# A change to a kernel

A Trainium2 kernel in raw Bass. Each change is traced through the code before it is run; then its result is given, and at the end why.

## The inputs

From the reference program:

~~~python
kernel_name = 'mk_decoder_postln_d1_seqx_r8_88cdb5'
~~~

The reference program's inputs, by name, type and shape:

~~~text
x: float32 [8, 256, 128]
ctx_1024: float32 [8, 512, 128]
L0_attn_ln_gamma: float32 [128]
L0_attn_ln_beta: float32 [128]
L0_attn_w_qkv: float32 [128, 3072]
L0_attn_w_out: float32 [1024, 128]
L0_attn_log_temp: float32 [1]
L0_xattn_Wq: float32 [128, 128]
L0_xattn_bq: float32 [128]
L0_xattn_Wk: float32 [128, 128]
L0_xattn_bk: float32 [128]
L0_xattn_Wv: float32 [128, 128]
L0_xattn_bv: float32 [128]
L0_xattn_ln_gamma: float32 [128]
L0_xattn_ln_beta: float32 [128]
L0_ffn_W1: float32 [512, 128]
L0_ffn_b1: float32 [512]
L0_ffn_W2: float32 [128, 512]
L0_ffn_b2: float32 [128]
~~~

## The kernel

This version passes the check below. Parts that the changes do not touch are left out, as marked.

~~~python
from contextlib import ExitStack
import numpy as np
import concourse.bass as bass
from concourse import mybir
F32, BF16 = mybir.dt.float32, mybir.dt.bfloat16
I16, U16, I32 = mybir.dt.int16, mybir.dt.uint16, mybir.dt.int32
ALU = mybir.AluOpType
ACT = mybir.ActivationFunctionType
AX = mybir.AxisListType
P = 128
B, N, D = 8, 256, 128
S = 512
HEADS, DH = 16, 64
INNER = HEADS * DH
TOK = B * N
TILES = TOK // P
OFFSET = 129.0
GROUPS = HEADS // 4
UNIT = 1024
BANK = 512
HID = 512
HC = HID // P
XHEADS = 16
XDH = D // XHEADS
EPS = 1e-5
TINY = 1e-8
STAGES = 4
KB = 512
FLOOR = -0.5 + 2.0 ** -16
GROW = float(np.nextafter(np.float32(127.25 / 127), np.float32(0)))
FINE = 2.0 ** 14
def head_of(g, pos):
    return 4 * g + 2 * (pos % 2) + pos // 2
def decoder_layer(nc, x, ctx_in, at_g, at_b, w_qkv, w_out, log_temp, x_wq, x_bq, x_wk, x_bk, x_wv,
# ... lines 35 to 37 left out
    with ctx:
        ctx.enter_context(nc.allow_non_contiguous_dma(reason="small vectors"))
        mem = ctx.enter_context(nc.sbuf_tensor("mem", [P, 200 * KB], BF16))
        def at(kb, shape, dt):
            n = int(np.prod(shape)) * (2 if dt in (F32, I32) else 1)
            start = int(kb * KB)
            v = mem[:, start:start + n]
            if dt != BF16:
                v = v.bitcast(dt)
            if len(shape) > 1:
                names = "abcd"[:len(shape)]
                v = v.rearrange(f"p ({' '.join(names)}) -> p {' '.join(names)}",
                                **{c: s for c, s in zip(names[1:], shape[1:])})
            return v
        def sb(name, shape, dt=F32):
            return ctx.enter_context(nc.sbuf_tensor(name, shape, dt))
        ps = ctx.enter_context(nc.psum_tensor("ps", [P, 8, BANK], F32))
        def sem(name):
            if name not in sems:
                sems[name] = ctx.enter_context(nc.semaphore(name))
            return sems[name]
# ... lines 59 to 75 left out
        w1_n = at(12, [HC, D], BF16)
        w2_n = at(13, [HID], BF16)
# ... lines 78 to 83 left out
        a1 = at(132, [B, D], F32)
        cs_T = at(136, [1, D], F32)[0:B]
        r2 = at(137, [1, D], F32)[0:B]
        bkv = at(138, [2, D], F32)[0:B]
        bv_sel = at(140, [B, D], F32)[0:B]
        bk_sel = at(144, [B, D], F32)[0:B]
        cs_sel = at(148, [B, B], F32)
        ctx_sum = at(150, [B, D], F32)
        xw_T = at(157.5, [2, D], F32)
# ... lines 93 to 115 left out
        def o_pair(bb, u):
            return o_fv[:, bb, u // 2, (u % 2) * UNIT:(u % 2 + 1) * UNIT]
# ... lines 118 to 141 left out
        ident_b = sb("ident_b", [P, P], BF16)
        ones_b = sb("ones_b", [3, P], BF16)
        w1T = sb("w1T", [P, HID], BF16)
        w2T = sb("w2T", [P, HC, D], BF16)
        fold1 = sb("fold1", [P, 8, P], I16)
        fold2 = fold1[:, :, 0:DH]
        diag = fold1[:].bitcast(F32).rearrange("p (k x) n -> p k (x n)", x=2)
# ... lines 149 to 185 left out
        def col(name):
            names.setdefault(name, len(names))
            assert len(names) <= 64
            return c[:, names[name]:names[name] + 1]
        block = ctx.enter_context(nc.Block())
        QKV_UNITS = 12
        QKV_MAX_DVE = (3, 7, 11)
        QKV_CODE_DVE = (2, 5, 8, 11)
        DOT_UNITS = 8
        DOT_MAX_DVE = (3, 7)
        QKV_MAX_RING = 4
        QKV_RING = 3
        DOT_RING = 4
        def rank(u, mine):
            return sum(1 for k in range(u + 1) if k in mine)
        def split(n, dve):
            return [u for u in range(n) if u not in dve], list(dve)
        @block.sync
        def _(sp):
# ... lines 205 to 212 left out
            def stage_group(phase, grp, slot):
                sp.wait_ge(sem(f"dots_{phase}_unit"), 2 * grp + 2)
                sp.dma_start(stage[:, slot], qk_g[:, grp]).then_inc(sem(f"staged_{phase}{slot}"), 16)
# ... lines 216 to 223 left out
            def transpose_group(grp, slot):
                sp.wait_ge(sem("fine"), 2 * grp + 6)
                sp.dma_start_transpose(
                    t_g[:, grp], fine_ring[:, slot].rearrange("p c n -> p (c n)").bitcast(BF16),
                ).then_inc(sem(f"transposed{slot}"), 16)
            sp.wait_ge(sem("xm_whole"), 1)
            sp.dma_start(m_dram, xm).then_inc(sem("xm_saved"), 16)
            sp.wait_ge(sem("dots_max_unit"), B * DOT_UNITS + 2 * STAGES)
            for s in range(STAGES):
                stage_group("codes", s, s)
# ... lines 234 to 241 left out
            def stage_v(b, h):
                sp.wait_ge(sem("av_group"), b * 4 + 12)
                sp.dma_start(v_stage[:, h], v_b[:, b]).then_inc(sem(f"v_staged{h}"), 16)
            for s in range(2):
                transpose_group(B * GROUPS - STAGES + s, s % 2)
            sp.wait_ge(sem("dots_codes_unit"), B * DOT_UNITS + 2 * STAGES)
            sp.dma_start(w_out_again, w_out.rearrange("(j p) d -> p j d", p=P)).then_inc(sem("w_out_again"), 16)
            sp.wait_ge(sem("exp_done"), B * DOT_UNITS + 4)
            for h in range(2):
                stage_v(h, h)
# ... lines 252 to 270 left out
        def _(pool):
            pl = nc.gpsimd
            count = [0]
            def link(ins):
                ins.then_inc(sem("pool_chain"), 1)
                count[0] += 1
                pool.wait_ge(sem("pool_chain"), count[0])
# ... lines 278 to 291 left out
            pl.memset(s512[:], float(S))
            pl.tensor_scalar(ident_b[:], ident[:], 1.0, 0.0, ALU.mult, ALU.add).then_inc(sem("consts"), 1)
            pl.memset(run_max, 0.0).then_inc(sem("run_max_zero"), 1)
            link(pl.memset(cs_sel, 0.0))
# ... lines 296 to 326 left out
            pl.tensor_tensor(xm, xm, ident[:].rearrange("p (o d) -> p o d", o=1).to_broadcast((P, B, D)),
                             ALU.add).then_inc(sem("xm_whole"), 1)
            pool.wait_ge(sem("xbv_ready"), 1)
            rest = xbv_col
            for k in range(3):
# ... lines 332 to 355 left out
            for slot in range(2):
                pool.wait_ge(sem(f"transposed{slot}"), 16 + 16 * B * GROUPS // 2)
            with pool.Fori(0, B // 2) as bb:
                for h in range(2):
# ... lines 360 to 367 left out
            def x1_beta(q):
                pool.wait_ge(sem("x1_part"), q + 1)
                pl.tensor_tensor(x1b[:, 4 * q:4 * q + 4], x1[:, 4 * q:4 * q + 4],
                                 gb_x[:, 1:2].to_broadcast((P, 4, D)), ALU.add).then_inc(sem("x1b_ready"), 1)
            def gamma_n2(q):
                pool.wait_ge(sem("n2_ready"), q + 1)
                pl.tensor_tensor(t1[:, 4 * q:4 * q + 4], t2[:, 4 * q:4 * q + 4],
                                 gb_x[:, 0:1].to_broadcast((P, 4, D)), ALU.mult).then_inc(sem("n2_scaled"), 1)
            def x2_b2(q):
                pool.wait_ge(sem("x2_ready"), q + 1)
                pl.tensor_tensor(x2b[:, 4 * q:4 * q + 4], x2[:, 4 * q:4 * q + 4],
                                 b2_b.to_broadcast((P, 4, D)), ALU.add).then_inc(sem("x2b_ready"), 1)
# ... lines 380 to 388 left out
        def _(pe):
            te = nc.tensor
            def mm(o_, l_, r_, start=True, stop=True):
                return te.matmul(o_, l_, r_, start=start, stop=stop)
            n_across = [0]
            def across(bank, src, n):
                n_across[0] += 1
                pe.wait_ge(sem("diagonals"), n_across[0])
                for k in range(0, n, 4):
                    m = min(4, n - k)
                    last = mm(ps[:, bank + k // 4, 0:m * P],
                              ones[:], src[:, k:k + m].rearrange("p k n -> p (k n)"))
                last.then_inc(sem("across"), 1)
            pe.wait_ge(sem("consts"), 1)
            across(7, diag6, 2)
# ... lines 404 to 417 left out
            last.then_inc(sem("gram_ps"), 1)
            pe.wait_ge(sem("xw_T"), 1)
            across(6, diag6[:, 2:6], 4)
            across(7, diag, 1)
            pe.wait_ge(sem("gram_ready"), 1)
            pe.wait_ge(sem("ctx_sum"), 1)
            for b in range(B):
                last = mm(ps[0:B, 4, 0:D], cs_sel[:, b], ctx_sum[:, b], b == 0, b == B - 1)
            last.then_inc(sem("cs_ps"), 1)
            pe.wait_ge(sem("cs_T"), 1)
            te.transpose(ps[:, 5, 0:B], cs_T[:, 0], ident[0:B, 0:B]).then_inc(sem("cs_T_ps"), 1)
            pe.wait_ge(sem("hT_ready"), 2)
            for half in range(2):
                mm(ps[:, half, :], cs_T[:, 0], bv_sel[:, 4 * half:4 * half + 4].rearrange("p b d -> p (b d)"),
                   True, False)
                for b in range(4 * half, 4 * half + 4):
                    last = mm(ps[:, half, (b % 4) * P:(b % 4 + 1) * P], gram[:, b], xw_T[:, 1], False, b % 4 == 3)
            last.then_inc(sem("a1_ps"), 1)
            pe.wait_ge(sem("cs_col"), 1)
            mm(ps[0:B, 4, 0:D], cs_col[:], xw_T[:, 1], True, False)
            mm(ps[0:B, 4, 0:D], s512[:], bkv[0:1, 1], False, True).then_inc(sem("r2_ps"), 1)
            w5 = w_codes.rearrange("p (s g j c) -> p s g j c", s=3, g=GROUPS, j=2)
            w_v = w_codes[:, 2 * INNER:3 * INNER]
            hT_t = hT_codes.rearrange("p (g k n) -> p g k n", g=GROUPS, k=4)
            def qkv_unit(gi, u, slot):
                for k in range(2):
                    if u < 8:
                        jj, kind, half = u // 4, (u // 2) % 2, u % 2
                        tok = half * UNIT + k * BANK
                        last = mm(ps[:, 2 * slot + k, :], w5[:, kind, gi, jj], hT_codes[:, tok:tok + BANK])
                    else:
                        last = mm(ps[:, 2 * slot + k, :], hT_t[:, gi, u - 8], w_v[:, k * BANK:(k + 1) * BANK])
                return last
            def free_slot(i, u, n, ring, dve, act_sem, dve_sem):
                acts, dves = split(n, dve)
                old = u - ring
                back = 1 if old < 0 else 0
                old %= n
                if old in dves:
                    pe.wait_ge(sem(dve_sem), (i + 1 - back) * len(dves) + rank(old, dves))
                else:
                    pe.wait_ge(sem(act_sem), (i + 1 - back) * len(acts) + rank(old, acts))
            pe.wait_ge(sem("a1_ready"), 1)
            pe.wait_ge(sem("r2_ready"), 1)
            pe.wait_ge(sem("w_codes"), 1)
            pe.wait_ge(sem("hT_codes"), 1)
            pe.wait_ge(sem("h_scale"), 1)
            with pe.Fori(0, GROUPS) as gi:
                for u in range(QKV_UNITS):
                    free_slot(gi, u, QKV_UNITS, QKV_MAX_RING, QKV_MAX_DVE, "qkv_max_act", "qkv_max_dve")
                    qkv_unit(gi, u, u % QKV_MAX_RING).then_inc(sem("qkv_max_unit"), 1)
            free_slot(GROUPS - 1, QKV_UNITS - 1 + QKV_MAX_RING, QKV_UNITS, QKV_MAX_RING, QKV_MAX_DVE,
                      "qkv_max_act", "qkv_max_dve")
            for half in range(2):
                mm(ps[:, 6 + half, :], xw_T[:, 0], a1[:, 4 * half:4 * half + 4].rearrange("p b d -> p (b d)"),
                   True, False)
                for b in range(4 * half, 4 * half + 4):
                    last = mm(ps[:, 6 + half, (b % 4) * P:(b % 4 + 1) * P], bk_sel[:, b], r2[:, 0],
                              False, b % 4 == 3)
            last.then_inc(sem("kv_ps"), 1)
            pe.sem_inc(sem("dots_max_unit"), 2 * STAGES)
            across(5, diag, 1)
            with pe.Fori(0, GROUPS) as gi:
                for u in range(QKV_UNITS):
                    free_slot(gi, u, QKV_UNITS, QKV_RING, QKV_CODE_DVE, "qkv_code_act", "qkv_code_dve")
                    qkv_unit(gi, u, u % QKV_RING).then_inc(sem("qkv_code_unit"), 1)
            pe.wait_ge(sem("kv_ready"), 2)
            pe.wait_ge(sem("xbq_loaded"), 16)
            for u in range(QKV_UNITS - 2, QKV_UNITS):
                free_slot(GROUPS - 1, u + QKV_RING, QKV_UNITS, QKV_RING, QKV_CODE_DVE,
                          "qkv_code_act", "qkv_code_dve")
            for half in range(2):
                rhs = kvm[:, 4 * half:4 * half + 4].rearrange("p b d -> p (b d)")
                mm(ps[:, 6 + half, :], xw_n[:, 0], rhs)
            for b in range(B):
                last = mm(ps[:, 5, b:b + 1], kvm[:, b], xbq_col[:])
            last.then_inc(sem("xm_ps"), 1)
            pe.wait_ge(sem("mlp_codes"), 1)
            b3 = ps[:, 3].bitcast(BF16).rearrange("p (k n) -> p k n", n=P)
            for k in range(HC):
                te.transpose(b3[:, k], w1_n[:, k], ident_b[:])
            for k in range(HC):
                last = te.transpose(b3[:, 4 + k], w2_n[:, k * P:(k + 1) * P], ident_b[:])
            last.then_inc(sem("mlp_T_ps"), 1)
            def dots_unit(u, slot):
                cq, st = u % 2, stage[:, u // 2]
                for pos in (0, 2, 1, 3):
                    part = slice(DH * (pos // 2), DH * (pos // 2) + DH)
                    last = mm(ps[:, 2 * slot + pos // 2, (pos % 2) * N:(pos % 2 + 1) * N],
                              st[part, pos % 2, cq * P:(cq + 1) * P], st[part, 2 + pos % 2, :])
                return last
            pe.wait_ge(sem("mlp_T"), 1)
            with pe.Fori(0, B) as b:
                for u in range(DOT_UNITS):
                    if u % 2 == 0:
                        pe.wait_ge(sem(f"staged_max{u // 2}"), b * 16 + 16)
                    free_slot(b, u, DOT_UNITS, DOT_RING, DOT_MAX_DVE, "dots_max_act", "dots_max_dve")
                    dots_unit(u, u % DOT_RING).then_inc(sem("dots_max_unit"), 1)
            pe.wait_ge(sem("xbv_parts"), 1)
            free_slot(B - 1, DOT_UNITS - 1 + DOT_RING, DOT_UNITS, DOT_RING, DOT_MAX_DVE,
                      "dots_max_act", "dots_max_dve")
            te.transpose(ps[0:3 * B, 6, 0:D], xbv_parts[:].rearrange("p k b -> p (k b)"), ident[:])\
                .then_inc(sem("xbv_T_ps"), 1)
            pe.sem_inc(sem("dots_codes_unit"), 2 * STAGES)
            pe.sem_inc(sem("av_group"), 16)
            pe.sem_inc(sem("y_ready_u"), 3)
            across(7, diag, 1)
            with pe.Fori(0, B) as b:
                for u in range(DOT_UNITS):
                    if u % 2 == 0:
                        pe.wait_ge(sem(f"staged_codes{u // 2}"), b * 16 + 16)
                    pe.wait_ge(sem("y_ready_u"), b * DOT_UNITS + u + 1)
                    dots_unit(u, u % DOT_RING).then_inc(sem("dots_codes_unit"), 1)
            across(0, diag, 1)
            pe.wait_ge(sem("attn_scale"), 1)
            with pe.Fori(0, B // 2) as bb:
                for h in range(2):
                    pe.wait_ge(sem("v_sum"), bb * 2 + h + 1)
                    for g in range(GROUPS):
                        slot = 2 * h + g // 2
                        if g % 2 == 0:
# ... lines 539 to 541 left out
                        for pj in range(2):
                            pair = 2 * g + pj
                            mm(ps[:, 2 * slot + g % 2, pj * N:(pj + 1) * N],
                               v_sum[:, h, pair * P:(pair + 1) * P], minus, True, False)
                            for odd in range(2):
                                pos = 2 * odd + pj
                                hd = head_of(g, pos)
                                for mc in range(2):
                                    last = mm(ps[DH * odd:DH * odd + DH, 2 * slot + g % 2, pj * N:(pj + 1) * N],
                                              v_stage[:, h, mc, hd * DH:(hd + 1) * DH],
                                              tc_[:, :, pos, mc, :], False, mc == 1)
                        last.then_inc(sem("av_group"), 1)
            across(0, diag, 1)
            pe.wait_ge(sem("o_scale"), 1)
            for b in range(B):
                pe.wait_ge(sem("o_codes_odd" if b % 2 else "o_codes"), b // 2 + 1)
                for cq in range(2):
                    t = 2 * b + cq
                    for j in range(8):
                        last = mm(ps[:, t // 4, (t % 4) * P:(t % 4 + 1) * P],
                                  o_codes[:, b, 2, j, cq * P:(cq + 1) * P], w_out_codes[:, j], j == 0, j == 7)
                if b % 2 == 1:
                    last.then_inc(sem("proj_bank"), 1)
            across(4, diag, 1)
            def transpose_x1(q):
                pe.wait_ge(sem("x1_part"), q + 1)
                for t in range(4 * q, 4 * q + 4):
                    last = te.transpose(ps[:, 4 + t // 4, (t % 4) * P:(t % 4 + 1) * P], x1[:, t], ident[:])
                last.then_inc(sem("x1T_ps"), 1)
            def cross_attention(q):
                pe.wait_ge(sem("x1T_ready"), q + 1)
                rows = xbv_again[:, 2 * q:2 * q + 2].rearrange("k b (o d) -> k b o d", o=1)
                mm(ps[:, q].rearrange("p (b o d) -> p b o d", b=2, o=2), ones_b[:],
                   rows.to_broadcast((3, 2, 2, D)), True, False)
                for t in range(4 * q, 4 * q + 4):
                    last = mm(ps[:, t // 4, (t % 4) * P:(t % 4 + 1) * P], x1T[:, t * P:(t + 1) * P],
                              xm_again[:, t // 2], False, t % 4 == 3)
                last.then_inc(sem("att_ps"), 1)
# ... lines 580 to 600 left out
            across(4, diag, 2)
            pe.wait_ge(sem("hid_codes"), HC)
            for t in range(TILES):
                for k in range(HC):
# ... lines 605 to 609 left out
        def _(act):
# ... lines 611 to 620 left out
            def sqrt_of(name):
                act.wait_ge(sem(name + "_var"), 1)
                sc.activation(sd[:], mv[:, :, 1], ACT.Sqrt, bias=col("eps"), scale=1.0)\
                    .then_inc(sem(name + "_sd"), 1)
# ... lines 625 to 631 left out
            act.wait_ge(sem("xw_T_ps"), 1)
            sc.activation(xw_T.rearrange("p k n -> p (k n)"), ps[:, 6, 0:2 * P], ACT.Copy).then_inc(sem("xw_T"), 1)
            act.wait_ge(sem("gram_ps"), 1)
            sc.activation(gram.rearrange("p b d -> p (b d)"), ps[:, 4:6].rearrange("p a n -> p (a n)"),
                          ACT.Copy).then_inc(sem("gram_ready"), 1)
            act.wait_ge(sem("w_scale"), 1)
            sc.activation(w_qkv_i, w_qkv_f, ACT.Copy, scale=i4[:, 2:3]).then_inc(sem("w_qkv_i"), 1)
            act.wait_ge(sem("cs_ps"), 1)
            sc.activation(cs_T[:, 0], ps[0:B, 4, 0:D], ACT.Copy).then_inc(sem("cs_T"), 1)
            act.wait_ge(sem("cs_T_ps"), 1)
            sc.activation(cs_col[:], ps[:, 5, 0:B], ACT.Copy).then_inc(sem("cs_col"), 1)
            act.wait_ge(sem("a1_ps"), 1)
            sc.activation(a1.rearrange("p b d -> p (b d)"), ps[:, 0:2].rearrange("p a n -> p (a n)"),
                          ACT.Copy).then_inc(sem("a1_ready"), 1)
            act.wait_ge(sem("r2_ps"), 1)
            sc.activation(r2[:, 0], ps[0:B, 4, 0:D], ACT.Copy).then_inc(sem("r2_ready"), 1)
            def max_units(phase, n, iters, dve, ring, scale):
                acts, _ = split(n, dve)
                act.sem_inc(sem(f"{phase}_max_act"), len(acts))
                prime = 2 * STAGES if phase == "dots" else 0
                with act.Fori(0, iters) as i:
                    for k, u in enumerate(acts):
                        act.wait_ge(sem(f"{phase}_max_unit"), i * n + u + 1 + prime)
                        act.wait_ge(sem(f"{phase}_folded"), i * len(acts) + k + 1)
                        s = 2 * (u % ring)
                        sc.activation(abs_t[:, k % 3], ps[:, s:s + 2].rearrange("p a n -> p (a n)"),
                                      ACT.Abs, scale=scale).then_inc(sem(f"{phase}_max_act"), 1)
            max_units("qkv", QKV_UNITS, GROUPS, QKV_MAX_DVE, QKV_MAX_RING, GROW)
            acts, _ = split(QKV_UNITS, QKV_CODE_DVE)
            act.sem_inc(sem("qkv_code_act"), len(acts))
            act.wait_ge(sem("qkv_scale"), 1)
            with act.Fori(0, GROUPS) as gi:
                for k, u in enumerate(acts):
                    act.wait_ge(sem("qkv_code_unit"), gi * QKV_UNITS + u + 1)
                    act.wait_ge(sem("cast_a"), gi * len(acts) + k + 1)
                    s = 2 * (u % QKV_RING)
                    sc.activation(code_i[:, k % 4], ps[:, s:s + 2].rearrange("p a n -> p (a n)"), ACT.Identity,
                                  scale=col("g_qkv"), bias=col("floor")).then_inc(sem("qkv_code_act"), 1)
            act.wait_ge(sem("xm_ps"), 1)
            sc.activation(xm.rearrange("p b d -> p (b d)"), ps[:, 6:8].rearrange("p a n -> p (a n)"),
                          ACT.Copy).then_inc(sem("xm_ready"), 1)
            sc.activation(xbv_col[:], ps[:, 5, 0:B], ACT.Copy).then_inc(sem("xbv_ready"), 1)
            act.wait_ge(sem("mlp_T_ps"), 1)
            b3 = ps[:, 3].bitcast(BF16)
            sc.activation(w1T[:], b3[:, 0:HID], ACT.Copy)
            sc.activation(w2T[:].rearrange("p k n -> p (k n)"), b3[:, HID:2 * HID], ACT.Copy)\
                .then_inc(sem("mlp_T"), 1)
            act.wait_ge(sem("dots_grow"), 1)
            max_units("dots", DOT_UNITS, B, DOT_MAX_DVE, DOT_RING, col("temp_grow"))
            act.wait_ge(sem("xbv_T_ps"), 1)
            sc.activation(xbv_rows, ps[0:3 * B, 6, 0:D], ACT.Copy).then_inc(sem("xbv_rows"), 1)
            sc.activation(col("warm"), col("eps"), ACT.Exp)
            act.wait_ge(sem("dots_scale"), 1)
            act.sem_inc(sem("exp_done"), 4)
            scale_reg = act.alloc_register("s_dots_bits")
            act.reg_load(scale_reg, col("s_dots")[0:1].bitcast(I32))
            with act.Fori(0, B) as b:
                for u in range(DOT_UNITS):
                    unit = b * DOT_UNITS + u
                    if u % 2 == 0:
                        act.wait_ge(sem("neg_max"), b * 4 + u // 2 + 1)
                    act.wait_ge(sem("fine"), unit + 1)
                    for pos in range(4):
                        ins = sc.activation(e_ring[:, u % 4, pos], y_ring[:, u % 4, pos], ACT.Exp,
                                            scale=scale_reg, bias=neg_max[:, u % 4, pos:pos + 1],
                                            accum_out=row_sum[:, u % 4, pos:pos + 1])
                    ins.then_inc(sem("exp_done"), 1)
            act.sem_inc(sem("o_abs"), 4)
            with act.Fori(0, B // 2) as bb:
                for u in range(4):
                    act.wait_ge(sem("av_group"), bb * 8 + 2 * u + 18)
                    src = ps[:, 2 * u:2 * u + 2].rearrange("p a n -> p (a n)")
                    sc.activation(o_pair(bb, u), src, ACT.Copy)
                    act.wait_ge(sem("o_folded"), bb * 4 + u + 1)
                    sc.activation(abs_o[:, u], src, ACT.Abs, scale=GROW).then_inc(sem("o_abs"), 1)
# ... lines 707 to 715 left out
            def sqrt_part(name, q):
                act.wait_ge(sem(name + "_var"), q + 1)
                sc.activation(sd[:, 4 * q:4 * q + 4], mv[:, 4 * q:4 * q + 4, 1], ACT.Sqrt, bias=col("eps"),
                              scale=1.0).then_inc(sem(name + "_sd"), 1)
            def x1T_part(q):
                act.wait_ge(sem("x1T_ps"), q + 1)
                sc.activation(x1T[:, q * BANK:(q + 1) * BANK], ps[:, 4 + q, :], ACT.Copy).then_inc(sem("x1T_ready"), 1)
            def norm2(q):
                act.wait_ge(sem("ln2_shift"), q + 1)
                for t in range(4 * q, 4 * q + 4):
                    ins = sc.activation(t2[:, t], ps[:, t // 4, (t % 4) * P:(t % 4 + 1) * P], ACT.Identity,
                                        scale=rsd[:, t:t + 1], bias=nmr[:, t:t + 1])
                ins.then_inc(sem("n2_ready"), 1)
            def sqrt1(q):
                sqrt_part("ln1", q)
            def sqrt2(q):
                sqrt_part("ln2", q)
            def sqrt3(q):
                sqrt_part("ln3", q)
# ... lines 735 to 741 left out
            b67 = ps[:, 6:8].rearrange("p a n -> p (a n)").bitcast(BF16)
            sc.activation(x2T[:, UNIT:], b67[:, UNIT:], ACT.Copy).then_inc(sem("x2T_ready"), 1)
            act.wait_ge(sem("b1_loaded"), 16)
            for hc in range(HC):
# ... lines 746 to 751 left out
            for hc in (1, 3):
                sc.activation(hid_i[:, hc], hid[:, hc], ACT.Copy, scale=col("inv")).then_inc(sem("hid_i_act"), 1)
            for q in range(4):
                sqrt_part("ln4", q)
        @block.vector
        def _(dve):
            ve = nc.vector
            count = [0]
            def link(ins):
                ins.then_inc(sem("dve_chain"), 1)
                count[0] += 1
                dve.wait_ge(sem("dve_chain"), count[0])
            def ts(o_, i_, s1, s2, op0, op1=None):
                if op1 is None:
                    return ve.tensor_scalar(o_, i_, s1, None, op0)
                return ve.tensor_scalar(o_, i_, s1, s2, op0, op1)
            def absmax(o_, i_):
                return ve.tensor_reduce(o_, i_, AX.X, ALU.max, apply_absolute_value=True)
            def across(vals, n, dg, bank, res):
                across_send(vals, n, dg)
                across_take(n, bank, res)
            n_taken = [0]
            def across_send(vals, n, dg):
                for k in range(n):
                    ins = ts(dg[:, k], ident[:], vals[:, k:k + 1], None, ALU.mult)
                ins.then_inc(sem("diagonals"), 1)
            def across_take(n, bank, res):
                n_taken[0] += 1
                dve.wait_ge(sem("across"), n_taken[0])
                for k in range(0, n, 4):
                    m = min(4, n - k)
                    ins = ve.tensor_reduce(res[:, k:k + m],
                                           ps[:, bank + k // 4, 0:m * P].rearrange("p (k n) -> p k n", n=P),
                                           AX.X, ALU.max)
                link(ins)
            def scale_of(grown, n, s_out, inv_out, factor=1.0):
                t_, ti, tu = cb[:, 0:n], cb[:, 0:n].bitcast(I16), cb[:, 0:n].bitcast(U16)
                link(ts(t_, grown, factor, TINY * GROW, ALU.mult, ALU.max))
                link(ts(ti, tu, float(1 - 6 * 128), None, ALU.add))
                link(ts(ti, ti, 0x7F80, None, ALU.bitwise_and))
                link(ts(cb[:, 8:8 + n].bitcast(I16), ti, -1.0, float(0x7F00), ALU.mult, ALU.add))
                ve.tensor_copy(s_out, t_)
                link(ve.tensor_copy(inv_out, cb[:, 8:8 + n]))
            def norm_stats(src, name):
                for t in range(TILES):
                    ins = ve.bn_stats(stats[:, t], src[:, t])
                link(ins)
                for t in range(TILES):
                    ins = ve.bn_aggr(mv[:, t], stats[:, t])
                ins.then_inc(sem(name + "_var"), 1)
                dve.wait_ge(sem(name + "_sd"), 1)
                link(ve.reciprocal(rsd[:], sd[:]))
            def norm(dst, src, t):
                return ts(dst[:, t], src[:, t], mv[:, t, 0:1], rsd[:, t:t + 1], ALU.subtract, ALU.mult)
# ... lines 806 to 863 left out
            link(ts(w2_i, w2_f, i2w[:, 1:2], None, ALU.mult))
            ve.tensor_copy(w1_n, w1_i)
            ve.tensor_copy(w2_n, w2_i).then_inc(sem("mlp_codes"), 1)
            dve.wait_ge(sem("temp_raw"), 1)
            link(ts(col("t4096"), col("temp_raw"), 4096.0, None, ALU.mult))
# ... lines 869 to 875 left out
            EARLY = 1
            def max_pass(phase, n, iters, dve_units, ring):
                acts, dves = split(n, dve_units)
                dve.sem_inc(sem(f"{phase}_max_dve"), len(dves))
                dve.sem_inc(sem(f"{phase}_folded"), 3)
                prime = 2 * STAGES if phase == "dots" else 0
                order = list(range(n))
                for u in dves:
                    order.remove(u)
                    order.insert(u - EARLY, u)
                with dve.Fori(0, iters) as i:
                    for u in order:
                        s = 2 * (u % ring)
                        if u in dves:
                            k = dves.index(u)
                            dve.wait_ge(sem(f"{phase}_max_unit"), i * n + u + 1 + prime)
                            absmax(d_max[:, bass.ds(i * len(dves) + k, 1)],
                                   ps[:, s:s + 2].rearrange("p a n -> p (a n)")).then_inc(sem(f"{phase}_max_dve"), 1)
                        else:
                            k = acts.index(u)
                            dve.wait_ge(sem(f"{phase}_max_act"), (i + 1) * len(acts) + k + 1)
                            dve.wait_ge(sem(f"{phase}_folded"), i * len(acts) + k + 1)
                            ve.tensor_tensor(run_max[:, k % 3], run_max[:, k % 3], abs_t[:, k % 3], ALU.max)\
                                .then_inc(sem(f"{phase}_folded"), 1)
                dve.wait_ge(sem(f"{phase}_folded"), iters * len(acts) + 3)
                dve.wait_ge(sem(f"{phase}_max_dve"), (iters + 1) * len(dves))
            def whole_max(phase, runs, n_d, factor):
                for k in range(1, runs.shape[1]):
                    link(ve.tensor_tensor(runs[:, 0], runs[:, 0], runs[:, k], ALU.max))
                link(ve.tensor_reduce(col("m"), runs[:, 0], AX.X, ALU.max))
                if n_d:
                    link(ve.tensor_reduce(col("md"), d_max[:, 0:n_d], AX.X, ALU.max))
                    link(ts(cb[:, 0:1], col("md"), factor, None, ALU.mult))
                    link(ts(col("m"), cb[:, 0:1], col("m"), None, ALU.max))
            dve.wait_ge(sem("run_max_zero"), 1)
            max_pass("qkv", QKV_UNITS, GROUPS, QKV_MAX_DVE, QKV_MAX_RING)
            whole_max("qkv", run_max, 3 * GROUPS, GROW)
            across(col("m"), 1, diag, 5, col("x"))
            scale_of(col("x"), 1, col("s_qkv"), col("i_qkv"), factor=col("s_hw"))
            ts(col("g_qkv"), col("s_hw"), col("i_qkv"), None, ALU.mult).then_inc(sem("qkv_scale"), 1)
            link(ts(col("s_qq"), col("s_qkv"), col("s_qkv"), None, ALU.mult))
            dve.wait_ge(sem("qkv_scale"), 1)
            dve.wait_ge(sem("kv_ps"), 1)
            for half in range(2):
                ve.tensor_tensor(kvm[:, 4 * half:4 * half + 4],
                                 ps[:, 6 + half].rearrange("p (b d) -> p b d", d=D),
                                 mask.rearrange("p (o d) -> p o d", o=1).to_broadcast((P, 4, D)),
                                 ALU.mult).then_inc(sem("kv_ready"), 1)
            acts, dves = split(QKV_UNITS, QKV_CODE_DVE)
            dve.sem_inc(sem("qkv_code_dve"), len(dves))
            dve.sem_inc(sem("cast_a"), 4)
            qk_h = qk.rearrange("p (f b) g s n -> p f b g s n", f=2)
            v_g = v_codes.rearrange("p (g k) n -> p g k n", k=4)
            def cast_unit(gi, u):
                if u in dves:
                    k = dves.index(u)
                    dve.wait_ge(sem("qkv_code_dve"), (gi + 1) * len(dves) + k + 1)
                    src = code_i[:, 4 + k]
                else:
                    k = acts.index(u)
                    dve.wait_ge(sem("qkv_code_act"), (gi + 1) * len(acts) + k + 1)
                    src = code_i[:, k % 4]
                if u < 8:
                    jj, kind, half = u // 4, (u // 2) % 2, u % 2
# ... lines 940 to 944 left out
                else:
                    ins.then_inc(sem("cast_v"), 1)
            with dve.Fori(0, GROUPS) as gi:
                for u in range(QKV_UNITS):
                    if u in dves:
                        dve.wait_ge(sem("qkv_code_unit"), gi * QKV_UNITS + u + 1)
                        s = 2 * (u % QKV_RING)
                        ts(code_i[:, 4 + dves.index(u)], ps[:, s:s + 2].rearrange("p a n -> p (a n)"),
                           col("g_qkv"), FLOOR, ALU.mult, ALU.add).then_inc(sem("qkv_code_dve"), 1)
                    if u:
                        cast_unit(gi, u - 1)
                cast_unit(gi, QKV_UNITS - 1)
            dve.wait_ge(sem("run_max_zero"), 2)
            max_pass("dots", DOT_UNITS, B, DOT_MAX_DVE, DOT_RING)
            whole_max("dots", run_max, len(DOT_MAX_DVE) * B, col("temp_grow"))
            across(col("m"), 1, diag, 7, col("x"))
            scale_of(col("x"), 1, col("s_dots"), col("i_dots"), factor=col("s_qq"))
            link(ts(col("g_dots"), col("s_qq"), col("temp"), col("i_dots"), ALU.mult, ALU.mult))
            ts(col("ns_dots"), col("s_dots"), -1.0, None, ALU.mult).then_inc(sem("dots_scale"), 1)
            dve.wait_ge(sem("dots_scale"), 1)
            dve.wait_ge(sem("xbv_rows"), 1)
            dve.sem_inc(sem("y_ready_u"), 1)
            for slot in range(2):
                dve.sem_inc(sem(f"transposed{slot}"), 16)
            def codes(unit, k):
                dve.wait_ge(sem("dots_codes_unit"), unit + 2 * STAGES + 1)
                dve.wait_ge(sem("exp_done"), unit + 1)
                ts(y_ring[:, k].rearrange("p h n -> p (h n)"),
                   ps[:, 2 * k:2 * k + 2].rearrange("p a n -> p (a n)"),
                   col("g_dots"), FLOOR, ALU.mult, ALU.add).then_inc(sem("y_ready_u"), 1)
            def row_reciprocals(unit, k):
                dve.wait_ge(sem("exp_done"), unit + 5)
                dve.wait_ge(sem("r_fine"), unit + 1)
                ve.reciprocal(row_inv[:, k], row_sum[:, k]).then_inc(sem("row_inv"), 1)
            def fold_reciprocals(grp, half):
                dve.wait_ge(sem("row_inv"), 2 * grp + 2)
                dve.wait_ge(sem("r_folded"), grp + 1)
                ve.tensor_tensor(r_run[:], r_run[:], row_inv[:, 2 * half:2 * half + 2], ALU.max)\
                    .then_inc(sem("r_folded"), 1)
            def step(grp, half, new, old):
                y = y_ring[:, 2 * half:2 * half + 2].rearrange("p u h n -> p (u h) n")
                dve.wait_ge(sem("y_ready_u"), 2 * grp + 6)
                ve.tensor_tensor(fold1[:], y[:, :, 0:P], y[:, :, P:N], ALU.max).then_inc(sem("fold1"), 1)
                fold_reciprocals(grp, half)
# ... lines 989 to 997 left out
                for k in range(2):
                    if new:
                        codes(2 * grp + 2 + k, 2 * (1 - half) + k)
                    if old and k == 1:
                        row_reciprocals(2 * grp - 1, 2 * (1 - half) + 1)
            groups = B * GROUPS
            ve.memset(r_run[:], 0.0)
            ve.memset(row_inv[:], 0.0).then_inc(sem("row_inv"), 4)
            dve.wait_ge(sem("row_inv"), 4)
            dve.sem_inc(sem("r_folded"), 1)
            codes(0, 0)
            codes(1, 1)
# ... lines 1010 to 1031 left out
            for slot in range(2):
                dve.wait_ge(sem(f"transposed{slot}"), 16 + 16 * B * GROUPS // 2)
            link(ve.memset(minus, -OFFSET))
            dve.sem_inc(sem("o_folded"), 1)
            def fold_o(nth, k):
                dve.wait_ge(sem("o_abs"), nth + 2)
                dve.wait_ge(sem("o_folded"), nth + 1)
                ve.tensor_tensor(run_o[:, 0], run_o[:, 0], abs_o[:, k], ALU.max).then_inc(sem("o_folded"), 1)
# ... lines 1040 to 1074 left out
            def quarter(q):
                return slice(4 * q, 4 * q + 4)
            def tile_stats(q, src, done):
                for t in range(4 * q, 4 * q + 4):
                    ins = ve.bn_stats(stats[:, t], src(t))
                ins.then_inc(sem(done), 1)
            def moments(name, q, stats_done):
                dve.wait_ge(sem(stats_done), q + 1)
                for t in range(4 * q, 4 * q + 4):
                    ins = ve.bn_aggr(mv[:, t], stats[:, t])
                ins.then_inc(sem(name + "_var"), 1)
            def factor(name, q):
                dve.wait_ge(sem(name + "_sd"), q + 1)
                ve.reciprocal(rsd[:, quarter(q)], sd[:, quarter(q)]).then_inc(sem(name + "_rsd"), 1)
            def normalise(name, dst, src, q, done):
                dve.wait_ge(sem(name + "_rsd"), q + 1)
                for t in range(4 * q, 4 * q + 4):
                    ins = norm(dst, src, t)
                ins.then_inc(sem(done), 1)
            def residual(q):
                dve.wait_ge(sem("p_i"), q + 1)
                ve.scalar_tensor_tensor(xr[:, quarter(q)], p_i[:, quarter(q)], col("s_proj"),
                                        x_again[:, quarter(q)], ALU.mult, ALU.add).then_inc(sem("xr"), 1)
            def stats1(q):
                dve.wait_ge(sem("xr"), q + 1)
                tile_stats(q, lambda t: xr[:, t], "ln1_stats")
            def moments1(q):
                moments("ln1", q, "ln1_stats")
            def factor1(q):
                factor("ln1", q)
            def norm1(q):
                normalise("ln1", x1, xr, q, "x1_part")
            def stats2(q):
                dve.wait_ge(sem("att_ps"), q + 1)
                tile_stats(q, lambda t: ps[:, t // 4, (t % 4) * P:(t % 4 + 1) * P], "ln2_stats")
            def moments2(q):
                moments("ln2", q, "ln2_stats")
            def factor2(q):
                factor("ln2", q)
            def shift2(q):
                dve.wait_ge(sem("ln2_rsd"), q + 1)
                ve.scalar_tensor_tensor(nmr[:, quarter(q)], mv[:, quarter(q), 0], -1.0, rsd[:, quarter(q)],
                                        ALU.mult, ALU.mult).then_inc(sem("ln2_shift"), 1)
            def sum3(q):
                dve.wait_ge(sem("n2_scaled"), q + 1)
                dve.wait_ge(sem("x1b_ready"), q + 1)
                ve.tensor_tensor(t3[:, quarter(q)], t1[:, quarter(q)], x1b[:, quarter(q)], ALU.add)\
                    .then_inc(sem("t3"), 1)
            def stats3(q):
                dve.wait_ge(sem("t3"), q + 1)
                tile_stats(q, lambda t: t3[:, t], "ln3_stats")
            def moments3(q):
                moments("ln3", q, "ln3_stats")
            def factor3(q):
                factor("ln3", q)
            def norm3(q):
                normalise("ln3", x2, t3, q, "x2_ready")
            def extremes(q):
                dve.wait_ge(sem("x2_ready"), q + 1)
                x2f = x2[:, quarter(q)].rearrange("p t d -> p (t d)")
                ve.tensor_reduce(m8[:, 0, q:q + 1], x2f, AX.X, ALU.max)
                ve.tensor_reduce(m8[:, 1, q:q + 1], x2f, AX.X, ALU.min, negate=True).then_inc(sem("x2_m"), 1)
# ... lines 1137 to 1149 left out
            def affine(name, src_max, bank, s_out):
                across(src_max, 2, diag, bank, x2c[:])
                link(ve.tensor_tensor(col("range"), x2c[:, 0:1], x2c[:, 1:2], ALU.add))
                link(ts(s_out, col("range"), 1.0 / 255, TINY, ALU.mult, ALU.max))
                ve.reciprocal(col("inv"), s_out).then_inc(sem(name + "_inv"), 1)
                dve.wait_ge(sem(name + "_inv"), 1)
                link(ts(gb_i[:, 0:1], x2c[:, 1:2], col("inv"), None, ALU.mult))
                link(ts(col("zp"), gb_i[:, 0:1], -128.0, -128.0, ALU.add, ALU.max))
                link(ts(col("zp"), col("zp"), 127.0, None, ALU.min))
                ts(col("lo"), col("zp"), -1.0, -128.0, ALU.mult, ALU.add)
                link(ts(col("hi"), col("zp"), -1.0, 127.0, ALU.mult, ALU.add))
# ... lines 1161 to 1183 left out
            def output(q):
                dve.wait_ge(sem("x2b_ready"), q + 1)
                dve.wait_ge(sem("mlp_ps"), q + 1)
                ve.scalar_tensor_tensor(xr[:, quarter(q)], ps[:, q].rearrange("p (t d) -> p t d", d=D),
                                        col("s_hw2"), x2b[:, quarter(q)], ALU.mult, ALU.add).then_inc(sem("y_sum"), 1)
            def stats4(q):
                dve.wait_ge(sem("y_sum"), q + 1)
                tile_stats(q, lambda t: xr[:, t], "ln4_stats")
            def moments4(q):
                moments("ln4", q, "ln4_stats")
            def factor4(q):
                factor("ln4", q)
            def norm4(q):
                normalise("ln4", y_out, xr, q, "y_ready")
# ... lines 1198 to 1203 left out
_INS = ["x", "ctx_1024", "L0_attn_ln_gamma", "L0_attn_ln_beta", "L0_attn_w_qkv", "L0_attn_w_out",
# ... lines 1205 to 1207 left out
def kernel(**inputs):
# ... lines 1209 to 1212 left out
    for name in _INS:
        a = np.ascontiguousarray(inputs[name])
        arrays[f"in_{name}"] = a
        args.append(nc.dram_tensor(f"in_{name}", a.shape, mybir.dt.from_np(a.dtype), kind="ExternalInput").ap())
    out = nc.dram_tensor("out_0", (B, N, D), F32, kind="ExternalOutput").ap()
    m_dram = nc.dram_tensor("xattn_matrix", (P, B, D), F32).ap()
    bv_dram = nc.dram_tensor("xattn_row", (3 * B, D), BF16).ap()
# ... lines 1220 to 1223 left out
~~~

## The check

Each version is built for the chip and then run in the instruction-level simulator with its race detector on. The run must end, and the outputs must be finite and agree with the reference within bounds. A version can fail by a data race, a semaphore race, a deadlock, NaN or inf, wrong values, a read of memory that it has not written, or a refusal by the build. The simulator fills memory that was never written with NaN and refuses most reads of bytes that still belong to an earlier tile.

## Change 1, to the kernel above

~~~diff
--- before.py
+++ after.py
@@ -466,17 +466,17 @@
                 for u in range(QKV_UNITS):
                     free_slot(gi, u, QKV_UNITS, QKV_MAX_RING, QKV_MAX_DVE, "qkv_max_act", "qkv_max_dve")
                     qkv_unit(gi, u, u % QKV_MAX_RING).then_inc(sem("qkv_max_unit"), 1)
-            free_slot(GROUPS - 1, QKV_UNITS - 1 + QKV_MAX_RING, QKV_UNITS, QKV_MAX_RING, QKV_MAX_DVE,
+            free_slot(GROUPS - 1, QKV_UNITS - 2 + QKV_MAX_RING, QKV_UNITS, QKV_MAX_RING, QKV_MAX_DVE,
                       "qkv_max_act", "qkv_max_dve")
             for half in range(2):
-                mm(ps[:, 6 + half, :], xw_T[:, 0], a1[:, 4 * half:4 * half + 4].rearrange("p b d -> p (b d)"),
+                mm(ps[:, 4 + half, :], xw_T[:, 0], a1[:, 4 * half:4 * half + 4].rearrange("p b d -> p (b d)"),
                    True, False)
                 for b in range(4 * half, 4 * half + 4):
-                    last = mm(ps[:, 6 + half, (b % 4) * P:(b % 4 + 1) * P], bk_sel[:, b], r2[:, 0],
+                    last = mm(ps[:, 4 + half, (b % 4) * P:(b % 4 + 1) * P], bk_sel[:, b], r2[:, 0],
                               False, b % 4 == 3)
             last.then_inc(sem("kv_ps"), 1)
             pe.sem_inc(sem("dots_max_unit"), 2 * STAGES)
-            across(5, diag, 1)
+            across(7, diag, 1)
             with pe.Fori(0, GROUPS) as gi:
                 for u in range(QKV_UNITS):
                     free_slot(gi, u, QKV_UNITS, QKV_RING, QKV_CODE_DVE, "qkv_code_act", "qkv_code_dve")
@@ -492,13 +492,6 @@
             for b in range(B):
                 last = mm(ps[:, 5, b:b + 1], kvm[:, b], xbq_col[:])
             last.then_inc(sem("xm_ps"), 1)
-            pe.wait_ge(sem("mlp_codes"), 1)
-            b3 = ps[:, 3].bitcast(BF16).rearrange("p (k n) -> p k n", n=P)
-            for k in range(HC):
-                te.transpose(b3[:, k], w1_n[:, k], ident_b[:])
-            for k in range(HC):
-                last = te.transpose(b3[:, 4 + k], w2_n[:, k * P:(k + 1) * P], ident_b[:])
-            last.then_inc(sem("mlp_T_ps"), 1)
             def dots_unit(u, slot):
                 cq, st = u % 2, stage[:, u // 2]
                 for pos in (0, 2, 1, 3):
@@ -506,13 +499,20 @@
                     last = mm(ps[:, 2 * slot + pos // 2, (pos % 2) * N:(pos % 2 + 1) * N],
                               st[part, pos % 2, cq * P:(cq + 1) * P], st[part, 2 + pos % 2, :])
                 return last
-            pe.wait_ge(sem("mlp_T"), 1)
+            pe.wait_ge(sem("xbv_ready"), 1)
             with pe.Fori(0, B) as b:
                 for u in range(DOT_UNITS):
                     if u % 2 == 0:
                         pe.wait_ge(sem(f"staged_max{u // 2}"), b * 16 + 16)
                     free_slot(b, u, DOT_UNITS, DOT_RING, DOT_MAX_DVE, "dots_max_act", "dots_max_dve")
                     dots_unit(u, u % DOT_RING).then_inc(sem("dots_max_unit"), 1)
+            pe.wait_ge(sem("mlp_codes"), 1)
+            b5 = ps[:, 5].bitcast(BF16).rearrange("p (k n) -> p k n", n=P)
+            for k in range(HC):
+                te.transpose(b5[:, k], w1_n[:, k], ident_b[:])
+            for k in range(HC):
+                last = te.transpose(b5[:, 4 + k], w2_n[:, k * P:(k + 1) * P], ident_b[:])
+            last.then_inc(sem("mlp_T_ps"), 1)
             pe.wait_ge(sem("xbv_parts"), 1)
             free_slot(B - 1, DOT_UNITS - 1 + DOT_RING, DOT_UNITS, DOT_RING, DOT_MAX_DVE,
                       "dots_max_act", "dots_max_dve")
@@ -520,7 +520,7 @@
                 .then_inc(sem("xbv_T_ps"), 1)
             pe.sem_inc(sem("dots_codes_unit"), 2 * STAGES)
             pe.sem_inc(sem("av_group"), 16)
-            pe.sem_inc(sem("y_ready_u"), 3)
+            pe.sem_inc(sem("y_ready_u"), 2)
             across(7, diag, 1)
             with pe.Fori(0, B) as b:
                 for u in range(DOT_UNITS):
@@ -671,13 +671,13 @@
             sc.activation(xm.rearrange("p b d -> p (b d)"), ps[:, 6:8].rearrange("p a n -> p (a n)"),
                           ACT.Copy).then_inc(sem("xm_ready"), 1)
             sc.activation(xbv_col[:], ps[:, 5, 0:B], ACT.Copy).then_inc(sem("xbv_ready"), 1)
-            act.wait_ge(sem("mlp_T_ps"), 1)
-            b3 = ps[:, 3].bitcast(BF16)
-            sc.activation(w1T[:], b3[:, 0:HID], ACT.Copy)
-            sc.activation(w2T[:].rearrange("p k n -> p (k n)"), b3[:, HID:2 * HID], ACT.Copy)\
-                .then_inc(sem("mlp_T"), 1)
             act.wait_ge(sem("dots_grow"), 1)
             max_units("dots", DOT_UNITS, B, DOT_MAX_DVE, DOT_RING, col("temp_grow"))
+            act.wait_ge(sem("mlp_T_ps"), 1)
+            b5 = ps[:, 5].bitcast(BF16)
+            sc.activation(w1T[:], b5[:, 0:HID], ACT.Copy)
+            sc.activation(w2T[:].rearrange("p k n -> p (k n)"), b5[:, HID:2 * HID], ACT.Copy)\
+                .then_inc(sem("mlp_T"), 1)
             act.wait_ge(sem("xbv_T_ps"), 1)
             sc.activation(xbv_rows, ps[0:3 * B, 6, 0:D], ACT.Copy).then_inc(sem("xbv_rows"), 1)
             sc.activation(col("warm"), col("eps"), ACT.Exp)
@@ -910,7 +910,7 @@
             dve.wait_ge(sem("run_max_zero"), 1)
             max_pass("qkv", QKV_UNITS, GROUPS, QKV_MAX_DVE, QKV_MAX_RING)
             whole_max("qkv", run_max, 3 * GROUPS, GROW)
-            across(col("m"), 1, diag, 5, col("x"))
+            across(col("m"), 1, diag, 7, col("x"))
             scale_of(col("x"), 1, col("s_qkv"), col("i_qkv"), factor=col("s_hw"))
             ts(col("g_qkv"), col("s_hw"), col("i_qkv"), None, ALU.mult).then_inc(sem("qkv_scale"), 1)
             link(ts(col("s_qq"), col("s_qkv"), col("s_qkv"), None, ALU.mult))
@@ -918,7 +918,7 @@
             dve.wait_ge(sem("kv_ps"), 1)
             for half in range(2):
                 ve.tensor_tensor(kvm[:, 4 * half:4 * half + 4],
-                                 ps[:, 6 + half].rearrange("p (b d) -> p b d", d=D),
+                                 ps[:, 4 + half].rearrange("p (b d) -> p b d", d=D),
                                  mask.rearrange("p (o d) -> p o d", o=1).to_broadcast((P, 4, D)),
                                  ALU.mult).then_inc(sem("kv_ready"), 1)
             acts, dves = split(QKV_UNITS, QKV_CODE_DVE)
@@ -962,8 +962,9 @@
             link(ts(col("g_dots"), col("s_qq"), col("temp"), col("i_dots"), ALU.mult, ALU.mult))
             ts(col("ns_dots"), col("s_dots"), -1.0, None, ALU.mult).then_inc(sem("dots_scale"), 1)
             dve.wait_ge(sem("dots_scale"), 1)
+            dve.wait_ge(sem("mlp_T"), 1)
             dve.wait_ge(sem("xbv_rows"), 1)
-            dve.sem_inc(sem("y_ready_u"), 1)
+            dve.sem_inc(sem("y_ready_u"), 2)
             for slot in range(2):
                 dve.sem_inc(sem(f"transposed{slot}"), 16)
             def codes(unit, k):
~~~

### Trace

1. Hunks in order.
 - PE, after the qkv max loop: `free_slot` index 15 becomes 14. The kv products move from banks 6-7 to 4-5.
 - PE: `across(5, diag, 1)` becomes bank 7.
 - PE: the w1/w2 transposes (bank 3, wait `mlp_codes`, inc `mlp_T_ps`) leave their place before the dots max loop. `wait mlp_T` there becomes `wait xbv_ready`. The transposes return after the loop in bank 5, ahead of the `xbv_parts` wait and the closing `free_slot`.
 - PE: `y_ready_u` head start 3 becomes 2.
 - ACT: the copies to `w1T`, `w2T` move after `max_units("dots")` and read bank 5.
 - DVE: `across` takes bank 7. `kvm` reads banks 4-5. A wait on `mlp_T` is added and its `y_ready_u` increment goes from 1 to 2.

2. Does the new `free_slot` release banks 4-5 before the kv products? u = 14, ring 4, so old = 10 and back = 0. Unit 10 is an ACT unit in slot 2, banks 4-5. The ACT list is 0,1,2,4,5,6,8,9,10, so its rank is 9 and the wait is `qkv_max_act >= 4*9 + 9 = 45`. The priming increment is 9 and four trips of nine give 36, so 45 is reached exactly when ACT has read the last unit 10. The index is right.

3. Does bank 7 stay free for `across(7, diag, 1)`? Slot 3 holds units 3, 7 and 11, all read by DVE. `max_pass` ends with `dve.wait_ge(sem("qkv_max_dve"), (4+1)*3)`, and only then come `whole_max` and the `diagonals` increment that PE waits for. Later readers match: DVE takes bank 7. The code loop has ring 3 and uses banks 0-5 only, so it leaves bank 7 alone until the xm products. Those follow the `kv_ready` wait and the release of unit 11, whose DVE read comes later in program order than the linked `across_take`. Closed.

4. Are the kv products in banks 4-5 read before the code loop reuses them? First trip: u = 0 and 1 go to banks 0-3. u = 2 has slot 2, banks 4-5; old = -1 becomes 11, back = 1, and 11 is a DVE unit of rank 4, so PE waits for `qkv_code_dve >= 4`. DVE meets that with `dve.sem_inc(sem("qkv_code_dve"), len(dves))`, placed after the two `kvm` operations that read `ps[:, 4 + half]`. Those operations increment `kv_ready`, but DVE does not wait on `kv_ready` before the `sem_inc`. The Trainium skill's PSUM page says that a semaphore op is executed on the sequencer, which waits only for dispatch of earlier instructions, so such an increment is no completion signal. PE's own wait for `kv_ready >= 2` comes only after the whole code loop. So unit 2 can write bank 4 or 5 while DVE still reads kv from it. This is an unordered pair. In the old banks 6-7 the code loop never touched the kv products.

5. Does `wait xbv_ready` cover what the dots loop overwrites? ACT reads banks 6-7 into `xm`, then bank 5 into `xbv_col`, which increments `xbv_ready`. ACT is a strict FIFO, and `xbv_ready` belongs to the later of two activations. Dots unit 2 writes banks 4-5 and unit 3 banks 6-7 after it. Bank 3 no longer holds transposes at that point. For banks 0-5 the last code units 10 and 11 were released before the xm products; unit 9, in slot 0, is an ACT unit before unit 10 in the FIFO. Closed.

6. Who still reads bank 5 when the moved transposes write it? Dots max loop: 8 units, ring 4, DVE units (3, 7), ACT units 0,1,2,4,5,6. The last trip is b = 7.
 - u = 5 uses slot 1, u = 6 uses slot 2 (banks 4-5), u = 7 uses slot 3 (banks 6-7).
 - Before u = 6, PE waits for old = 2: `dots_max_act >= 8*6 + 3 = 51`. ACT's read of unit 2 is done.
 - Before u = 7, PE waits for old = 3: `dots_max_dve >= 8*2 + 1 = 17`. That says nothing of unit 6.
 - After u = 7, PE meets only `pe.wait_ge(sem("mlp_codes"), 1)`.

 `mlp_codes` is incremented by DVE at `ve.tensor_copy(w2_n, w2_i)`, ahead of even the qkv max pass, so it is long met. The transposes then write `b5 = ps[:, 5]` at once.

7. Meanwhile ACT reads unit 6 of trip 7 with `sc.activation(abs_t[:, k % 3], ps[:, 4:6] ..., ACT.Abs)`. It starts only after `dots_max_unit >= 7*8 + 6 + 1 + 8 = 71`, the increment of unit 6 itself, and also waits for a fold. Could a later wait close this? The `free_slot(B - 1, 11, ...)` after the transposes gives old = 7, a DVE unit, `dots_max_dve >= 18`; it comes after the writes and names the other engine. `xbv_parts` also comes after. The completion that is needed is `dots_max_act >= 8*6 + 6 = 54`, and PE never waits for it before the transposes. The write therefore has no order with ACT's read of bank 5. PE needs only the four matmuls of unit 7 before transposing, while ACT reads 1024 elements per partition. The PSUM page calls a TensorE write with a ScalarE read of one bank and quadrant a collision with wrong data.

8. Legality of the moved copies: the transposes are bf16 into a bf16 view of one bank, 8 x 128 x 2 = 2048 bytes, as before. `b5` starts on the bank and runs are even. ACT's first copy has no increment, but the second follows it in FIFO order and carries `mlp_T`. Whether a left-out line reuses `w1_n` or `w2_n` in the meantime cannot be settled from the printed lines.

9. Do the `y_ready_u` counts and the new waits hang? Old head start 3 + 1 = 4; new 2 + 2 = 4, so later totals are unchanged. Units 0 and 1 go to banks 0-3. Unit 2 needs 3, reached only after DVE has waited for `mlp_T` and `xbv_rows`, so banks 5 and 6 are read first. ACT waits for `mlp_T_ps`, which PE gives without needing anything of ACT after the loop. Then `xbv_T_ps` follows, needing `xbv_parts` from earlier work and unit 7's DVE read. DVE's `across` needs PE's bank 7, which comes after both. No cycle appears.

10. Weighing: two unordered pairs stand. The first met is the kv read in banks 4-5 against code unit 2, resting on `sem_inc` not being a completion. The second, transposes into bank 5 against ACT's read of the last dots unit 6, does not depend on that point: no wait exists at all. Damage to the maximum could also alter values, but the race detector should report first. The forecast is a data race in PSUM.

Verdict before the run: it fails with a data race (chance of passing: 3 in 100).

### Result

The version failed with a data race.

~~~text
PsumBankConflict: PSUM bank conflict (core 0): PE WRITE(ps) and the earlier DVE READ(ps) both use PSUM bank 4, partitions 0-31, and nothing orders them: the earlier instruction is DVE instruction #179 and engine PE is only synchronized with DVE instructions through #178.
Prior Instruction I-2427 : DVE TensorTensor wait:S[kv_ps]>=1 out=[dt.float32@mem_set:[[51200, 128], [1, 512]]] in=[dt.float32@ps_set+2048:[[4096, 128], [1, 512]], dt.float32@mem_set+40832:[[51200, 128], [0, 4], [1, 128]]] op=AluOpType.mult  update:S[kv_ready]++1
Current Instruction I-905 :  PE Matmult out=[dt.float32@ps_set+2048:[[4096, 128], [1, 512]]] in=[dt.bfloat16@mem_set+12288:[[102400, 128], [1, 512]], dt.bfloat16@mem_set:R[PE_tmp_903][[102400, 128], [1, 128]]] start_tensor_calc=True stop_tensor_calc=True tile_size=(128, 128) tile_position=(0, 0) 
~~~

## Trying a fix

Step 4 found this: DVE #179 is the `kvm` multiply reading `ps` offset 2048, bank 4, and incrementing `kv_ready`; PE I-905 is code unit 2. PE must wait for `kv_ready` before the loop. Step 7's bank 5 race needs `dots_max_act` 54 before the transposes.

~~~diff
--- before.py
+++ after.py
@@ -478,9 +478,9 @@
             pe.sem_inc(sem("dots_max_unit"), 2 * STAGES)
             across(7, diag, 1)
+            pe.wait_ge(sem("kv_ready"), 2)
             with pe.Fori(0, GROUPS) as gi:
                 for u in range(QKV_UNITS):
                     free_slot(gi, u, QKV_UNITS, QKV_RING, QKV_CODE_DVE, "qkv_code_act", "qkv_code_dve")
                     qkv_unit(gi, u, u % QKV_RING).then_inc(sem("qkv_code_unit"), 1)
-            pe.wait_ge(sem("kv_ready"), 2)
             pe.wait_ge(sem("xbq_loaded"), 16)
             for u in range(QKV_UNITS - 2, QKV_UNITS):
@@ -507,4 +507,6 @@
                     free_slot(b, u, DOT_UNITS, DOT_RING, DOT_MAX_DVE, "dots_max_act", "dots_max_dve")
                     dots_unit(u, u % DOT_RING).then_inc(sem("dots_max_unit"), 1)
+            free_slot(B - 1, DOT_UNITS - 2 + DOT_RING, DOT_UNITS, DOT_RING, DOT_MAX_DVE,
+                      "dots_max_act", "dots_max_dve")
             pe.wait_ge(sem("mlp_codes"), 1)
             b5 = ps[:, 5].bitcast(BF16).rearrange("p (k n) -> p k n", n=P)
~~~

Both `kvm` reads finish before code unit 2, and DVE needs only `kv_ps` and the bank 7 result, which PE has already issued. Index 10 selects old unit 6, so the new wait is 8*6 + 6 = 54, the final ACT count, reachable because unit 7 is already issued. The remaining risk is left-out lines that reuse `w1_n` or `w2_n` during the dots pass; a pass is more likely than not. Chance of passing: 82 in 100.

The patched version passed the check.

The pass confirms the `kv_ready` wait cures the reported fault, with no deadlock; the patched version was not run on a chip. Code units 0 and 1, in banks 0-3, now also wait, which the fault did not require: the "must" in "PE must wait for `kv_ready` before the loop" is too strict, since a wait ahead of unit 2 gives the same order. The bank 5 wait was not tested alone. "DVE needs only `kv_ps` and the bank 7 result" omits `qkv_scale`, which DVE increments itself.

## Why change 1 failed

The rule that decides it is in the Trainium skill's PSUM page: a semaphore increment run by the sequencer waits only for dispatch of earlier engine instructions. Before the change the products stood in banks 6-7, which the code loop's ring of 3 does not touch, so the loop needed no order with the reads; PE waited for `kv_ready` before its next writes to those banks, the xm products.

A chip is exposed too: the page describes a TensorE write and VectorE read in one bank and quadrant as a collision.

The trace in hindsight. The forecast was right, and step 4 decided it. The message settles the doubt step 10 left about `sem_inc`. These recounts hold: 45, 15, 51, 17, 71, 54, 18 and head start 4.

The second fault, in steps 6 and 7, was not reached by the failing run. The patched version waits for `dots_max_act` at 54 before the transposes, so it does not have that pair. Step 9 took `xbv_parts` from left-out lines; step 8 left reuse of `w1_n` and `w2_n` open, and the patched version passed with both still read after the dots max loop.

To carry over. When PSUM results move into banks that a following ring loop uses, check that the first write to those banks comes after a wait on the completion of every read of them; a priming `sem_inc` that follows the reads in program order alone does not give it. When a block moves behind a loop, check the last reader of its new bank on each engine.
